# A change to a kernel

A Trainium2 kernel in raw Bass. Each change is traced through the code before it is run; then its result is given, and at the end why.

## The inputs

The reference program's inputs, by name, type and shape:

~~~text
L0_attn_a_x: float32 [1, 2048, 128]
L0_attn_a_W_qkv: float32 [128, 384]
L0_attn_a_q_scale: float32 [128]
L0_attn_a_k_scale: float32 [128]
L0_attn_a_W_out: float32 [128, 128]
L0_attn_b_key_w: float32 [128, 128]
L0_attn_b_key_b: float32 [128]
L0_attn_b_vq_w: float32 [256, 128]
L0_attn_b_out_w: float32 [128, 128]
L0_attn_b_out_b: float32 [128]
L0_ffn_W_r: float32 [128, 128]
L0_ffn_W_k: float32 [128, 128]
L0_ffn_W_v: float32 [128, 128]
L0_ffn_mu_r: float32 [128]
L0_ffn_mu_k: float32 [128]
L1_attn_a_Wq: float32 [128, 128]
L1_attn_a_Wk: float32 [128, 128]
L1_attn_a_Wv: float32 [128, 128]
L1_attn_a_Wo: float32 [128, 128]
L1_attn_a_gn_w: float32 [128]
L1_attn_a_gn_b: float32 [128]
L1_attn_b_Wq: float32 [128, 128]
L1_attn_b_Wk: float32 [128, 128]
L1_attn_b_Wv: float32 [128, 128]
L1_attn_b_Wo: float32 [128, 128]
L1_attn_b_gamma: float32 [128]
L1_attn_b_beta: float32 [128]
L1_attn_b_Wg1: float32 [128, 8]
L1_attn_b_Wg2: float32 [8, 128]
L1_ffn_gate_w: float32 [128, 8]
L1_ffn_w1: float32 [8, 128, 512]
L1_ffn_w2: float32 [8, 512, 128]
L1_ffn_w3: float32 [8, 128, 512]
~~~

## The kernel

This version passes the check below. Parts that the changes do not touch are left out, as marked.

~~~python
import concourse.bass as bass
from concourse import mybir
from contextlib import ExitStack
FP32 = mybir.dt.float32
BF16 = mybir.dt.bfloat16
ACT = mybir.ActivationFunctionType
ALU = mybir.AluOpType
AX = mybir.AxisListType
T = 2048
D = 128
H = 16
HD = D // H
P = 128
NT = T // P
CH = 512
NC = T // CH
TPC = CH // P
E = 8
F = 512
NF = F // P
PARTS = 3
KROWS = PARTS * PARTS * HD
GH = 4
NG = H // GH
NEG = -1.0e30
C_IDENT = 0
C_PICK = C_IDENT + P
C_HEAD = C_PICK + HD * P
C_RET = C_HEAD + P
C_LT = C_RET + 1
C_RANK = C_LT + 1
C_QMASK = C_RANK + E
C_KMASK = C_QMASK + P
C_F32 = C_KMASK + P
WEIGHTS = [("qkv", 3 * D), ("wout", D), ("wr", D), ("wk", D), ("wv", D), ("hk", D), ("hv", D), ("hq", D), ("ho", D),
           ("rq", D), ("rk", D), ("rv", D), ("ro", D), ("lq", D), ("lk", D), ("lv", D), ("lo", D), ("lg1", HD),
           ("gate", E)]
VECTORS = ["q_scale", "k_scale", "key_b", "mu_r", "mu_k", "gn_w", "gn_b", "gamma", "beta"]
LOADS = 4 + len(WEIGHTS) + len(VECTORS)
def build(nc, io):
    ctx = ExitStack()
    with ctx:
        def sb(name, shape, dt=FP32):
            return ctx.enter_context(nc.sbuf_tensor(name, shape, dt))
        stage_sems = []
        def sem(name):
            stage_sems.append(nc.alloc_semaphore(name=name))
            return stage_sems[-1]
        def end_stage():
            with nc.Block() as block:
                @block.gpsimd
                def _(pool):
                    nc.clear_and_free_semaphores(stage_sems)
            stage_sems.clear()
        x = sb("x", [P, NT, D])
        xn = sb("xn", [P, NT, D])
        xt = sb("xt", [P, 1 + T])
        xT = xt[:, 1:1 + T]
        cst = sb("cst", [P, C_F32])
        cstb = sb("cstb", [P, 3 * P], BF16)
        w = {}
        for name, width in WEIGHTS:
            w[name] = sb("w_" + name, [P, width])
        w["lg2"] = sb("w_lg2", [HD, D])
        vec = sb("vec", [P, len(VECTORS)])
        col = {name: vec[:, i:i + 1] for i, name in enumerate(VECTORS)}
        out_bias = sb("out_bias", [P, D])
        w1 = sb("w1", [P, E, F])
        w3 = sb("w3", [P, E, F])
        w2 = sb("w2", [P, E, NF, D])
        stats = sb("stats", [P, 2 * NT, 6])
        small = sb("small", [P, 10, 2 * NT])
        neghalf = sb("neghalf", [P, NT])
        arena = sb("arena", [P, 24 * 1024 + 8])
        ps = ctx.enter_context(nc.psum_tensor("ps", [P, 8, CH], FP32))
        ident = cst[:, C_IDENT:C_IDENT + P]
        pick = cst[:, C_PICK:C_PICK + HD * P].rearrange("p (e m) -> p e m", e=HD)
        head_mean = cst[:, C_HEAD:C_HEAD + P]
        rank = cst[:, C_RANK:C_RANK + E]
        identb, qmask, kmask = (cstb[:, i * P:(i + 1) * P] for i in range(3))
        q_parts = nc.dram_tensor("q_parts", [H, PARTS, HD, T], BF16, kind="Internal").ap()
        k_parts = nc.dram_tensor("k_parts", [H, 2 * PARTS - 1, HD, T], BF16, kind="Internal").ap()
        loaded = ctx.enter_context(nc.semaphore("loaded"))
        moe_loaded = ctx.enter_context(nc.semaphore("moe_loaded"))
        class Chain:
            def __init__(self, eng, s):
                self.eng, self.s, self.n = eng, s, 0
            def __call__(self, ins):
                self.n += 1
                ins.then_inc(self.s, 1)
                self.eng.wait_ge(self.s, self.n)
        class Norm:
            def __init__(self, name, src, dst, n, eps, banks=(0, 1)):
                self.src, self.dst, self.n, self.eps, self.banks = src, dst, n, eps, banks
                self.chain = sem(name + "_chain")
                self.var_ready = sem(name + "_var_ready")
                self.rstd_ready = sem(name + "_rstd_ready")
                self.normed = sem(name + "_normed")
                self.turned = sem(name + "_turned")
                self.out = sem(name + "_out")
            def vector(self, dve):
                n = self.n
                link = Chain(dve, self.chain)
                st = stats[:, 0:n, :]
                for t in range(n):
                    ins = nc.vector.bn_stats(st[:, t, :], self.src[:, t, :])
                link(ins)
                me, se, mo, so = st[:, :, 1], st[:, :, 2], st[:, :, 4], st[:, :, 5]
                mean, diff, m2, sq, var = (small[:, i, 0:n] for i in range(5))
                link(nc.vector.tensor_tensor(mean, me, mo, ALU.add))
                link(nc.vector.tensor_tensor(diff, me, mo, ALU.subtract))
                link(nc.vector.tensor_tensor(m2, se, so, ALU.add))
                link(nc.vector.tensor_tensor(sq, diff, diff, ALU.mult))
                link(nc.vector.tensor_scalar(mean, mean, 0.5, None, ALU.mult))
                link(nc.vector.tensor_scalar(m2, m2, 1.0 / D, self.eps, ALU.mult, ALU.add))
                nc.vector.scalar_tensor_tensor(out=var, in0=sq, scalar=0.25, in1=m2, op0=ALU.mult,
                                               op1=ALU.add).then_inc(self.var_ready, 1)
                for g in range(n // 4):
                    dve.wait_ge(self.rstd_ready, g + 1)
                    for t in range(4 * g, 4 * g + 4):
                        ins = nc.vector.tensor_scalar(self.dst[:, t, :], self.src[:, t, :], small[:, 0, t:t + 1],
                                                      small[:, 5, t:t + 1], ALU.subtract, ALU.mult)
                    ins.then_inc(self.normed, 1)
            def gpsimd(self, pool):
                pool.wait_ge(self.var_ready, 1)
                for g in range(self.n // 4):
                    nc.gpsimd.tensor_tensor(small[:, 5, 4 * g:4 * g + 4], small[:, 4, 4 * g:4 * g + 4],
                                            neghalf[:, 0:4], ALU.pow).then_inc(self.rstd_ready, 1)
            def tensor(self, pe):
# ... lines 130 to 143 left out
            def _(sp):
                sp.dma_start(x[:], io["x"].rearrange("a (t p) d -> p (a t) d", p=P)).then_inc(loaded, 16)
                sp.dma_start(cst[:], io["cst"]).then_inc(loaded, 16)
                for name, _ in WEIGHTS:
                    sp.dma_start(w[name][:], io[name]).then_inc(loaded, 16)
                sp.dma_start(w["lg2"][:], io["lg2"]).then_inc(loaded, 16)
                sp.dma_start(out_bias[:], io["out_b"].rearrange("(a n) -> a n", a=1).to_broadcast([P, D])).then_inc(loaded, 16)
                for i, name in enumerate(VECTORS):
                    sp.dma_start(vec[:, i:i + 1], io[name].rearrange("(n a) -> n a", a=1)).then_inc(loaded, 16)
                sp.wait_ge(loaded, 16 * LOADS)
            @block.vector
            def _(dve):
                nc.vector.memset(xt[:, 0:1], 0.0)
                nc.vector.memset(neghalf[:], -0.5)
                dve.wait_ge(loaded, 16 * LOADS)
                nc.vector.tensor_copy(identb, ident)
                nc.vector.tensor_copy(cstb[:, P:3 * P], cst[:, C_QMASK:C_QMASK + 2 * P])
        def load_experts():
            with nc.Block() as block:
                @block.sync
                def _(sp):
                    sp.dma_start(w1[:], io["w1"].rearrange("e h f -> h e f")).then_inc(moe_loaded, 16)
                    sp.dma_start(w3[:], io["w3"].rearrange("e h f -> h e f")).then_inc(moe_loaded, 16)
                    sp.dma_start(w2[:], io["w2"].rearrange("e (t f) h -> f e t h", f=P)).then_inc(moe_loaded, 16)
        def softmax_attention():
            QK = GH * T // 2
            Qs = [arena[:, 2 * b * QK:(2 * b + 1) * QK].bitcast(BF16).rearrange("p (j t) -> p j t", j=GH) for b in (0, 1)]
            Ks = [arena[:, (2 * b + 1) * QK:(2 * b + 2) * QK].bitcast(BF16).rearrange("p (j t) -> p j t", j=GH) for b in (0, 1)]
            at = 4 * QK
            probs = arena[:, at:at + 2 * GH * CH].rearrange("p (b j q) -> p b j q", b=2, j=GH)
# ... lines 174 to 176 left out
            feat = arena[:, 4 * NT * D:6 * NT * D].rearrange("p (s t) -> p s t", s=2)
            parts = arena[:, 6 * NT * D:9 * NT * D].bitcast(BF16).rearrange("p (s r t) -> p s r t", s=2, r=PARTS)
            rest = arena[:, 9 * NT * D:9 * NT * D + 2 * T].rearrange("p (s t) -> p s t", s=2)
            ctxt = xn
            with ExitStack() as mem:
                def own(name, shape, dt=FP32):
                    return mem.enter_context(nc.sbuf_tensor(name, shape, dt))
# ... lines 184 to 189 left out
                rec = own("rec", [P, 2, TPC, GH])
                mpart = own("mpart", [P, GH, TPC, NC])
                negmax = own("negmax", [P, 2, GH, TPC])
                mwide = own("mwide", [P, GH, P // GH], BF16)
                mparts = mwide[:, :, 0:PARTS * TPC].rearrange("p j (r t) -> p j r t", r=PARTS)
                ones = own("ones", [PARTS, T], BF16)
                mrow = own("mrow", [P, P], BF16)
                norm = Norm("a0", x, xn, NT, 1e-5)
                qkn_norm = Norm("a1", qk, qkn, 2 * NT, 1e-6, banks=(6, 7))
                projected = sem("a_projected")
                split_out = sem("a_split_out")
                v_out = sem("a_v_out")
                scaled = sem("a_scaled")
                with nc.Block() as block:
                    @block.vector
                    def _(dve):
                        dve.wait_ge(loaded, 16 * LOADS)
                        nc.vector.tensor_scalar(qscaled[:], col["q_scale"], float(HD) ** -0.5, None, ALU.mult).then_inc(scaled, 1)
                        norm.vector(dve)
                        for t in range(NT):
                            dve.wait_ge(projected, t + 1)
                            dve.wait_ge(split_out, t + 1)
                            nc.vector.tensor_copy(vaug[:, t, :, 0:HD],
                                                  ps[:, 2 + t % 4, 2 * D:3 * D].rearrange("p (h d) -> p h d", h=H)).then_inc(v_out, 1)
                    @block.gpsimd
                    def _(pool):
                        nc.gpsimd.memset(vaug[:, :, :, HD:HD + 1], 1.0)
                        norm.gpsimd(pool)
                    @block.tensor
                    def _(pe):
                        pe.wait_ge(loaded, 16 * LOADS)
                        norm.tensor(pe)
                        for t in range(NT):
                            pe.wait_ge(norm.out, t // TPC + 1)
                            if t >= 4:
                                pe.wait_ge(v_out, t - 3)
                            nc.tensor.matmul(ps[:, 2 + t % 4, 0:3 * D], xT[:, t * P:(t + 1) * P], w["qkv"][:],
                                             start=True, stop=True).then_inc(projected, 1)
                    @block.scalar
                    def _(act):
                        norm.scalar(act)
                        for t in range(NT):
                            act.wait_ge(projected, t + 1)
                            nc.scalar.copy(qk.rearrange("p (s t) d -> p s t d", s=2)[:, :, t, :],
                                           ps[:, 2 + t % 4, 0:2 * D].rearrange("p (s d) -> p s d", s=2)).then_inc(split_out, 1)
                high = sem("a_high")
                mid = sem("a_mid")
                rest_ready = sem("a_rest_ready")
                low = sem("a_low")
                stored = sem("a_stored")
                with nc.Block() as block:
                    @block.vector
                    def _(dve):
                        qkn_norm.vector(dve)
                        link = Chain(dve, sem("a_split_chain"))
                        for s in range(2):
                            for c in range(NC):
                                g = s * NC + c
                                o = slice(c * CH, (c + 1) * CH)
                                dve.wait_ge(high, g + 1)
                                nc.vector.tensor_tensor(rest[:, s, o], feat[:, s, o], parts[:, s, 0, o],
                                                        ALU.subtract).then_inc(rest_ready, 1)
                                dve.wait_ge(mid, g + 1)
                                nc.vector.tensor_tensor(parts[:, s, 2, o], rest[:, s, o], parts[:, s, 1, o],
                                                        ALU.subtract).then_inc(low, 1)
                    @block.gpsimd
                    def _(pool):
                        qkn_norm.gpsimd(pool)
                    @block.tensor
                    def _(pe):
                        qkn_norm.tensor(pe)
                    @block.scalar
                    def _(act):
                        act.wait_ge(scaled, 1)
                        for g in range(2 * NC):
                            s, c = g // NC, g % NC
                            o = slice(c * CH, (c + 1) * CH)
                            act.wait_ge(qkn_norm.turned, g + 1)
                            nc.scalar.mul(feat[:, s, o], ps[:, 6 + g % 2, :],
                                          qscaled[:, 0:1] if s == 0 else col["k_scale"]).then_inc(qkn_norm.out, 1)
                            act.wait_ge(qkn_norm.out, g + 1)
                            nc.scalar.copy(parts[:, s, 0, o], feat[:, s, o]).then_inc(high, 1)
                            act.wait_ge(rest_ready, g + 1)
                            nc.scalar.copy(parts[:, s, 1, o], rest[:, s, o]).then_inc(mid, 1)
                    @block.sync
                    def _(sp):
                        for s, dst, n in ((0, q_parts, PARTS), (1, k_parts, 2 * PARTS - 1)):
                            sp.wait_ge(low, NC * (s + 1))
                            for r in range(n):
                                sp.dma_start(dst[:, r],
                                             parts[:, s, r % PARTS, :]).then_inc(stored, 16)
                        sp.wait_ge(stored, 16 * (3 * PARTS - 1))
                STEPS = [(0, 0), (0, 1), (0, 2), (0, 3), (1, 3), (1, 2), (1, 1), (1, 0)]
                UNITS = [TPC * (c + 1) for _, c in STEPS]
                CHUNKS = [GH * TPC * (c + 1) for _, c in STEPS]
                NU, NM, NS = sum(UNITS), sum(CHUNKS), len(STEPS)
                u0 = [sum(UNITS[:k]) for k in range(NS + 1)]
                m0 = [sum(CHUNKS[:k]) for k in range(NS + 1)]
                stack_loaded = [sem("a_stack_a"), sem("a_stack_b")]
                ones_set = sem("a_ones_set")
                ones_loaded = sem("a_ones_loaded")
                vg_ready = sem("a_vg_ready")
                vg_zero = sem("a_vg_zero")
                s_ready = sem("a_s_ready")
                s_read = sem("a_s_read")
                max_split = sem("a_max_split")
                max_turned = sem("a_max_turned")
                max_row = sem("a_max_row")
                max_set = sem("a_max_set")
                st_ready = sem("a_st_ready")
                exp_done = sem("a_exp_done")
                pv_done = sem("a_pv_done")
                o_out = sem("a_o_out")
                o_turned = sem("a_o_turned")
                o_kept = sem("a_o_kept")
                link_sem = sem("a_link")
                ST, S, O, TR = 0, 4, 6, 7
                with nc.Block() as block:
                    @block.sync
                    def _(sp):
                        sp.wait_ge(ones_set, 1)
                        for b in (0, 1):
                            for j in range(GH):
                                sp.dma_start(Ks[b][KROWS:KROWS + PARTS, j, :], ones[:]).then_inc(ones_loaded, 16)
                        def load(g):
                            b = g % 2
                            for j in range(GH):
                                h = g * GH + j
                                sp.dma_start(Qs[b][0:KROWS, j, :], bass.AP(
                                    tensor=q_parts.tensor, offset=h * PARTS * HD * T,
                                    ap=[[0, PARTS], [T, PARTS * HD], [1, T]])).then_inc(stack_loaded[b], 16)
                                sp.dma_start(Ks[b][0:KROWS, j, :], bass.AP(
                                    tensor=k_parts.tensor, offset=h * (2 * PARTS - 1) * HD * T,
                                    ap=[[HD * T, PARTS], [T, PARTS * HD], [1, T]])).then_inc(stack_loaded[b], 16)
                        def set_maxima(i, k):
                            b, c = STEPS[k]
                            n = i * NS + k + 1
                            sp.wait_ge(max_row, n)
                            for j in range(GH):
                                sp.dma_start(Qs[b][KROWS:KROWS + PARTS, j, c * CH:(c + 1) * CH],
                                             mrow[j * P // GH:j * P // GH + PARTS * TPC, :]).then_inc(max_set, 16)
                            sp.wait_ge(max_set, 16 * GH * n)
                        load(0)
                        load(1)
                        for i in range(2):
                            for k in range(NS):
                                set_maxima(i, k)
                                if i == 0 and k == 4:
                                    sp.wait_ge(pv_done, u0[4])
                                    load(2)
                            if i == 0:
                                sp.wait_ge(pv_done, NU)
                                load(3)
                    @block.gpsimd
                    def _(pool):
                        nc.gpsimd.memset(ones[:], 1.0).then_inc(ones_set, 1)
                        nc.gpsimd.memset(vg, 0.0).then_inc(vg_zero, 1)
                        pool.wait_ge(vg_zero, 1)
                        for g in range(NG):
                            if g >= 2:
                                pool.wait_ge(pv_done, u0[4] if g == 2 else NU)
                            nc.gpsimd.tensor_copy(vg[:, g % 2, :, :, 0:HD + 1],
                                                  vaug[:, :, g * GH:(g + 1) * GH, :]).then_inc(vg_ready, 1)
                    def keep_values(dve, i, k):
                        b, c = STEPS[k]
                        dve.wait_ge(o_turned, i * NS + k + 1)
                        o = ps[:, TR, :].rearrange("p (t j m) -> p t j m", t=TPC, j=GH)
                        nc.vector.reciprocal(rec[:, k % 2], o[:, :, :, HD]).then_inc(link_sem, 1)
                        dve.wait_ge(link_sem, i * (5 * NS) + (5 * (k + 2) - 1 if k < NS - 1 else 5 * NS))
                        for t in range(TPC):
                            ins = nc.vector.tensor_tensor(
                                ctxt[:, c * TPC + t, bass.ds(i * (2 * GH * HD) + b * GH * HD, GH * HD)].rearrange("p (j d) -> p j d", j=GH),
                                o[:, t, :, 0:HD],
                                rec[:, k % 2, t].rearrange("p (j a) -> p j a", a=1).to_broadcast([P, GH, HD]), ALU.mult)
                        ins.then_inc(o_kept, 1)
                    @block.vector
                    def _(dve):
                        nc.vector.memset(mwide[:], 0.0)
                        with dve.Fori(0, 2) as i:
                            for k, (b, c) in enumerate(STEPS):
                                n = m0[k]
                                for t in range(TPC):
                                    for j in range(GH):
                                        for kc in range(c + 1):
                                            width = CH if kc < c else (t + 1) * P
                                            dve.wait_ge(s_ready, i * NM + n + 1)
                                            nc.vector.tensor_reduce(out=mpart[:, j, t, kc:kc + 1], in_=ps[:, S + n % 2, 0:width],
                                                                    axis=AX.X, op=ALU.max).then_inc(s_read, 1)
                                            n += 1
                                dve.wait_ge(s_read, i * NM + n)
                                base = i * (5 * NS) + max(0, 5 * k - 1)
                                m, r1 = negmax[:, 0], negmax[:, 1]
                                nc.vector.tensor_reduce(out=m, in_=mpart[:, :, :, 0:c + 1],
                                                        axis=AX.X, op=ALU.max, negate=True).then_inc(link_sem, 1)
                                dve.wait_ge(link_sem, base + 1)
                                if k >= 1:
                                    dve.wait_ge(max_turned, i * NS + k)
                                nc.vector.tensor_copy(mparts[:, :, 0, :], m).then_inc(link_sem, 1)
                                dve.wait_ge(link_sem, base + 2)
                                nc.vector.tensor_tensor(r1, m, mparts[:, :, 0, :], ALU.subtract).then_inc(link_sem, 1)
                                dve.wait_ge(link_sem, base + 3)
                                nc.vector.tensor_copy(mparts[:, :, 1, :], r1).then_inc(link_sem, 1)
                                dve.wait_ge(link_sem, base + 4)
                                nc.vector.tensor_tensor(mparts[:, :, 2, :], r1, mparts[:, :, 1, :], ALU.subtract).then_inc(max_split, 1)
                                if k >= 1:
                                    keep_values(dve, i, k - 1)
                            keep_values(dve, i, NS - 1)
                            dve.wait_ge(max_set, i * (16 * GH * NS) + 16 * GH * NS)
                    def rows_of_maxima(act, i, k):
                        act.wait_ge(max_turned, i * NS + k + 1)
                        if k >= 1:
                            act.wait_ge(max_set, i * (16 * GH * NS) + 16 * GH * k)
                        nc.scalar.copy(mrow[:], ps[:, TR, 0:P // 2].bitcast(BF16)).then_inc(max_row, 1)
                    @block.tensor
                    def _(pe):
                        def scores_for_max(i, k):
                            b, c = STEPS[k]
                            n = m0[k]
                            for t in range(TPC):
                                for j in range(GH):
                                    q = Qs[b][0:KROWS, j, (c * TPC + t) * P:(c * TPC + t + 1) * P]
                                    for kc in range(c + 1):
                                        diagonal = kc == c
                                        width = (t + 1) * P if diagonal else CH
                                        if n >= 2:
                                            pe.wait_ge(s_read, i * NM + n - 1)
                                        out = ps[:, S + n % 2, 0:width]
                                        ins = nc.tensor.matmul(out, q, Ks[b][0:KROWS, j, kc * CH:kc * CH + width],
                                                               start=True, stop=not diagonal)
                                        if diagonal:
                                            ins = nc.tensor.matmul(out[:, width - P:width], identb, qmask, start=False, stop=True)
                                        ins.then_inc(s_ready, 1)
                                        n += 1
                                        yield
                        def turn_maxima(i, k):
                            pe.wait_ge(max_split, i * NS + k + 1)
                            if k >= 1:
                                pe.wait_ge(o_kept, i * NS + k - 1)
                            nc.tensor.transpose(ps[:, TR, 0:P // 2].bitcast(BF16), mwide[:].rearrange("p j m -> p (j m)"),
                                                identb).then_inc(max_turned, 1)
                        def values(i, k, kt):
                            b, c = STEPS[k]
                            n = u0[k] + kt
                            off = max(0, (kt - c * TPC) * P)
                            pe.wait_ge(exp_done, i * (2 * NU) + 2 * n + 2)
                            if kt == 0 and k >= 1:
                                pe.wait_ge(o_out, i * NS + k)
                            for j in range(GH):
                                ins = nc.tensor.matmul(ps[32 * j:32 * j + 32, O, off:CH], vg[:, b, kt, j, :],
                                                       probs[:, n % 2, j, off:CH], start=kt == 0, stop=kt == UNITS[k] - 1)
                            ins.then_inc(pv_done, 1)
                        def turn_values(i, k):
                            pe.wait_ge(o_out, i * NS + k + 1)
                            if k >= 1:
                                pe.wait_ge(o_kept, i * NS + k)
                            if k + 1 < NS:
                                pe.wait_ge(max_row, i * NS + k + 2)
                            for t in range(TPC):
                                ins = nc.tensor.transpose(ps[:, TR, t * P:(t + 1) * P], osb[:, k % 2, t * P:(t + 1) * P], ident)
                            ins.then_inc(o_turned, 1)
                        pe.wait_ge(ones_loaded, 16 * 2 * GH)
                        pe.wait_ge(stack_loaded[0], 16 * 2 * GH)
                        with pe.Fori(0, 2) as i:
                            pe.wait_ge(stack_loaded[0], i * (16 * 2 * GH) + 16 * 2 * GH)
                            for _ in scores_for_max(i, 0):
                                pass
                            turn_maxima(i, 0)
                            for k, (b, c) in enumerate(STEPS):
                                if k == 3:
                                    pe.wait_ge(stack_loaded[1], i * (16 * 2 * GH) + 16 * 2 * GH)
                                pe.wait_ge(max_set, i * (16 * GH * NS) + 16 * GH * (k + 1))
                                pe.wait_ge(vg_ready, i * 2 + b + 1)
                                ahead = scores_for_max(i, k + 1) if k + 1 < NS else iter(())
                                todo = CHUNKS[k + 1] if k + 1 < NS else 0
                                given, slots = 0, 4 * UNITS[k]
                                def maxima(slot, given):
                                    while given * slots < todo * slot:
                                        next(ahead)
                                        given += 1
                                    return given
                                for kt in range(UNITS[k]):
                                    n = u0[k] + kt
                                    off = max(0, (kt - c * TPC) * P)
                                    diagonal = kt >= c * TPC
                                    for pair in range(2):
                                        if n >= 1:
                                            pe.wait_ge(exp_done, i * (2 * NU) + 2 * n - 1 + pair)
                                        for j in (2 * pair, 2 * pair + 1):
                                            ins = nc.tensor.matmul(ps[:, ST + j, off:CH],
                                                                   Ks[b][0:KROWS + PARTS, j, kt * P:(kt + 1) * P],
                                                                   Qs[b][0:KROWS + PARTS, j, c * CH + off:(c + 1) * CH],
                                                                   start=True, stop=not diagonal)
                                            if diagonal:
                                                ins = nc.tensor.matmul(ps[:, ST + j, off:off + P], identb, kmask, start=False, stop=True)
                                        ins.then_inc(st_ready, 1)
                                        given = maxima(4 * kt + 1 + pair, given)
                                    if kt >= 1:
                                        values(i, k, kt - 1)
                                    given = maxima(4 * kt + 4, given)
                                if k + 1 < NS:
                                    for _ in ahead:
                                        pass
                                values(i, k, UNITS[k] - 1)
                                if k + 1 < NS:
                                    turn_maxima(i, k + 1)
                                turn_values(i, k)
                            pe.wait_ge(s_read, i * NM + NM)
                            pe.wait_ge(exp_done, i * (2 * NU) + 2 * NU)
                            pe.wait_ge(o_kept, i * NS + NS)
                    @block.scalar
                    def _(act):
                        with act.Fori(0, 2) as i:
                            for k, (b, c) in enumerate(STEPS):
                                if k == 0:
                                    rows_of_maxima(act, i, 0)
                                for kt in range(UNITS[k]):
                                    n = u0[k] + kt
                                    off = max(0, (kt - c * TPC) * P)
                                    if n >= 2:
                                        act.wait_ge(pv_done, i * NU + n - 1)
                                    for pair in range(2):
                                        act.wait_ge(st_ready, i * (2 * NU) + 2 * n + pair + 1)
                                        nc.scalar.activation(probs[:, n % 2, 2 * pair:2 * pair + 2, off:CH],
                                                             ps[:, ST + 2 * pair:ST + 2 * pair + 2, off:CH], ACT.Exp).then_inc(exp_done, 1)
                                act.wait_ge(pv_done, i * NU + u0[k + 1])
                                nc.scalar.copy(osb[:, k % 2, :], ps[:, O, :]).then_inc(o_out, 1)
                                if k + 1 < NS:
                                    rows_of_maxima(act, i, k + 1)
                            act.wait_ge(o_kept, i * NS + NS)
                            act.wait_ge(max_set, i * (16 * GH * NS) + 16 * GH * NS)
                project_out("a_out", ctxt, w["wout"], None)
        def project_out(name, src, weight, source_norm):
            turned = sem(name + "_turned")
            copied = sem(name + "_copied")
            product = sem(name + "_product")
            added = sem(name + "_added")
            with nc.Block() as block:
                @block.tensor
                def _(pe):
                    for g in range(NC):
                        if g >= 2:
                            pe.wait_ge(copied, g - 1)
                        for t in range(TPC):
                            ins = nc.tensor.transpose(ps[:, g % 2, t * P:(t + 1) * P], src[:, g * TPC + t, :], ident)
                        ins.then_inc(turned, 1)
                    for g in range(NC):
                        pe.wait_ge(copied, g + 1)
                        if g >= 2:
                            pe.wait_ge(added, g - 1)
                        for t in range(TPC):
                            ins = nc.tensor.matmul(ps[:, 2 + g % 2, t * P:(t + 1) * P],
                                                   xT[:, (g * TPC + t) * P:(g * TPC + t + 1) * P], weight[:], start=True, stop=True)
                        ins.then_inc(product, 1)
                @block.scalar
                def _(act):
                    for g in range(NC):
                        act.wait_ge(turned, g + 1)
                        nc.scalar.copy(xT[:, g * CH:(g + 1) * CH], ps[:, g % 2, :]).then_inc(copied, 1)
                @block.vector
                def _(dve):
                    for g in range(NC):
                        dve.wait_ge(product, g + 1)
                        xs = x[:, g * TPC:(g + 1) * TPC, :].rearrange("p t d -> p (t d)")
                        nc.vector.tensor_tensor(xs, ps[:, 2 + g % 2, :], xs, ALU.add).then_inc(added, 1)
        def channel_mix(name):
            xr = arena[:, 0:T]
            xk = arena[:, T:2 * T]
            diff = arena[:, 2 * T:3 * T]
            rk = arena[:, 3 * T:4 * T]
            ka = arena[:, 4 * T:5 * T]
            r = arena[:, 5 * T:6 * T]
            rv = arena[:, 6 * T:7 * T]
            norm = Norm(name, x, xn, NT, 1e-5)
            differed = sem(name + "_differed")
            mixed_r = sem(name + "_mixed_r")
            k_ready = sem(name + "_k_ready")
            k_relu = sem(name + "_k_relu")
            k_squared = sem(name + "_k_squared")
            r_ready = sem(name + "_r_ready")
            r_out = sem(name + "_r_out")
            v_ready = sem(name + "_v_ready")
            gated = sem(name + "_gated")
            with nc.Block() as block:
                @block.vector
                def _(dve):
                    norm.vector(dve)
                    for c in range(NC):
                        o = slice(c * CH, (c + 1) * CH)
                        dve.wait_ge(differed, c + 1)
                        nc.vector.scalar_tensor_tensor(out=xk[:, o], in0=diff[:, o], scalar=col["mu_k"], in1=xt[:, o],
                                                       op0=ALU.mult, op1=ALU.add)
                        nc.vector.scalar_tensor_tensor(out=xr[:, o], in0=diff[:, o], scalar=col["mu_r"], in1=xt[:, o],
                                                       op0=ALU.mult, op1=ALU.add).then_inc(mixed_r, 1)
                    for c in range(NC):
                        o = slice(c * CH, (c + 1) * CH)
                        dve.wait_ge(v_ready, c + 1)
                        dve.wait_ge(r_out, c + 1)
                        nc.vector.tensor_tensor(rv[:, o], ps[:, 6 + c % 2, :], r[:, o], ALU.mult).then_inc(gated, 1)
                        dve.wait_ge(gated, c + 1)
                        xs = x[:, c * TPC:(c + 1) * TPC, :].rearrange("p t d -> p (t d)")
                        nc.vector.tensor_tensor(xs, rv[:, o], xs, ALU.add)
                @block.gpsimd
                def _(pool):
                    norm.gpsimd(pool)
                    for c in range(NC):
                        pool.wait_ge(norm.out, c + 1)
                        nc.gpsimd.tensor_tensor(diff[:, c * CH:(c + 1) * CH], xT[:, c * CH:(c + 1) * CH],
                                                xt[:, c * CH:(c + 1) * CH], ALU.subtract).then_inc(differed, 1)
                    for c in range(NC):
                        o = slice(c * CH, (c + 1) * CH)
                        pool.wait_ge(k_relu, c + 1)
                        nc.gpsimd.tensor_tensor(ka[:, o], rk[:, o], rk[:, o], ALU.mult).then_inc(k_squared, 1)
                @block.scalar
                def _(act):
                    norm.scalar(act)
                    for c in range(NC):
                        o = slice(c * CH, (c + 1) * CH)
                        act.wait_ge(k_ready, c + 1)
                        nc.scalar.activation(rk[:, o], ps[:, 2 + c % 2, :], ACT.Relu).then_inc(k_relu, 1)
                        act.wait_ge(r_ready, c + 1)
                        nc.scalar.activation(r[:, o], ps[:, 4 + c % 2, :], ACT.Sigmoid).then_inc(r_out, 1)
                @block.tensor
                def _(pe):
                    norm.tensor(pe)
                    def value(c):
                        pe.wait_ge(k_squared, c + 1)
                        if c >= 2:
                            pe.wait_ge(gated, c - 1)
                        for t in range(TPC):
                            ins = nc.tensor.matmul(ps[:, 6 + c % 2, t * P:(t + 1) * P],
                                                   ka[:, c * CH + t * P:c * CH + (t + 1) * P], w["wv"][:], start=True, stop=True)
                        ins.then_inc(v_ready, 1)
                    for c in range(NC):
                        pe.wait_ge(mixed_r, c + 1)
                        if c >= 2:
                            pe.wait_ge(k_relu, c - 1)
                        nc.tensor.matmul(ps[:, 2 + c % 2, :], w["wk"][:], xk[:, c * CH:(c + 1) * CH],
                                         start=True, stop=True).then_inc(k_ready, 1)
                        if c >= 2:
                            pe.wait_ge(r_out, c - 1)
                        for t in range(TPC):
                            ins = nc.tensor.matmul(ps[:, 4 + c % 2, t * P:(t + 1) * P],
                                                   xr[:, c * CH + t * P:c * CH + (t + 1) * P], w["wr"][:], start=True, stop=True)
                        ins.then_inc(r_ready, 1)
                        if c >= 1:
                            value(c - 1)
                    value(NC - 1)
        def linear_attention(name, kind):
            wq, wk, wv = {"gated": ("hq", "hk", "hv"), "retention": ("rq", "rk", "rv"), "lightning": ("lq", "lk", "lv")}[kind]
            at = [0]
            def take(words):
                at[0] += words
                return arena[:, at[0] - words:at[0]]
# ... lines 643 to 675 left out
            with nc.Block() as block:
                @block.gpsimd
                def _(pool):
                    wvT = w[wv][:].rearrange("p (h e) -> p h e", e=HD)
                    for e in range(HD):
                        nc.gpsimd.tensor_copy(vrep[:, e], wvT[:, :, e:e + 1].to_broadcast([P, H, HD])).then_inc(rep_ready, 1)
                    if kind == "gated":
                        nc.gpsimd.tensor_scalar(negb, col["key_b"], -1.0, None, ALU.mult).then_inc(rep_ready, 1)
                    norm.gpsimd(pool)
                    for c in range(NC):
                        for e in range(HD):
                            n = c * HD + e
                            pool.wait_ge(scanned, n + 1)
                            if e == 0:
                                pool.wait_ge(kq_out, 2 * c + 2)
                                if c >= 1:
                                    pool.wait_ge(summed, c)
                            nc.gpsimd.tensor_tensor(z[:, e, :], state[:, c % 2, e, :], q[:, c % 2, :], ALU.mult).then_inc(z_ready, 1)
                def add(dve, c):
                    dve.wait_ge(summed, c + 1)
# ... lines 696 to 700 left out
                def _(dve):
                    norm.vector(dve)
                    for c in range(NC):
                        for e in range(HD):
                            n = c * HD + e
                            if kind == "lightning":
                                dve.wait_ge(v_out, n + 1)
                                v_in = vs[:, n % 2, :]
                            else:
                                dve.wait_ge(v_ready, n + 1)
                                v_in = ps[:, 4 + n % 2, :]
                            dve.wait_ge(kq_out, 2 * c + 1)
                            nc.vector.tensor_tensor(upd[:, n % 2, :], v_in, k[:, c % 2, :], ALU.mult).then_inc(upd_ready, 1)
                            dve.wait_ge(upd_ready, n + 1)
                            if c >= 2:
                                dve.wait_ge(z_ready, n - 2 * HD + 1)
                            if c >= 1:
                                dve.wait_ge(scanned, n - HD + 1)
                            a = dec[:, c % 2, :] if kind == "gated" else \
                                cst[:, C_RET if kind == "retention" else C_LT:][:, 0:1].to_broadcast([P, CH])
                            nc.vector.tensor_tensor_scan(
                                out=state[:, c % 2, e, :], data0=a, data1=upd[:, n % 2, :],
                                initial=0.0 if c == 0 else state[:, 1 - c % 2, e, CH - 1:CH],
                                op0=ALU.mult, op1=ALU.add).then_inc(scanned, 1)
                        if kind == "gated" and c >= 1:
                            add(dve, c - 1)
                    if kind == "gated":
                        add(dve, NC - 1)
# ... lines 729 to 822 left out
                def _(sp):
                    if kind == "gated":
                        for e in range(HD):
                            sp.dma_start(orep[:, e, :], bass.AP(tensor=io["ho"].tensor, offset=e * D,
                                                                ap=[[HD * D, H], [0, HD], [1, D]])).then_inc(orep_loaded, 16)
# ... lines 828 to 831 left out
        def retention_out(name, y, z):
# ... lines 833 to 845 left out
            with nc.Block() as block:
                @block.vector
                def _(dve):
                    link = Chain(dve, link_sem)
                    for c in range(NC):
                        ins = nc.vector.bn_stats(st[:, c, :], y[:, c * CH:(c + 1) * CH])
                    link(ins)
                    nc.vector.bn_aggr(mv, st.rearrange("p c s -> p (c s)")).then_inc(stat_ready, 1)
                    dve.wait_ge(head_mean_ready, 1)
                    link(nc.vector.tensor_copy(sc[:, 0:1], ps[:, 0, 0:1]))
                    link(nc.vector.tensor_tensor(dev[:, 0:1], mv[:, 0:1], sc[:, 0:1], ALU.subtract))
                    link(nc.vector.tensor_tensor(dev[:, 1:2], dev[:, 0:1], dev[:, 0:1], ALU.mult))
                    nc.vector.tensor_tensor(dev[:, 2:3], dev[:, 1:2], mv[:, 1:2], ALU.add).then_inc(dev_ready, 1)
                    dve.wait_ge(head_var_ready, 1)
                    nc.vector.tensor_scalar(sc[:, 1:2], ps[:, 1, 0:1], 1e-5, None, ALU.add).then_inc(var_ready, 1)
                    dve.wait_ge(rstd_ready, 1)
                    link(nc.vector.tensor_tensor(sc[:, 3:4], sc[:, 2:3], col["gn_w"], ALU.mult))
                    for c in range(NC):
                        o = slice(c * CH, (c + 1) * CH)
                        link(nc.vector.tensor_scalar(yn[:, o], y[:, o], sc[:, 0:1], sc[:, 3:4], ALU.subtract, ALU.mult))
                        nc.vector.tensor_scalar(yn[:, o], yn[:, o], col["gn_b"], None, ALU.add).then_inc(normed, 1)
                    for c in range(NC):
                        dve.wait_ge(product, c + 1)
                        xs = x[:, c * TPC:(c + 1) * TPC, :].rearrange("p t d -> p (t d)")
                        nc.vector.tensor_tensor(xs, ps[:, 2 + c % 2, :], xs, ALU.add).then_inc(added, 1)
                @block.gpsimd
                def _(pool):
                    pool.wait_ge(var_ready, 1)
                    nc.gpsimd.tensor_tensor(sc[:, 2:3], sc[:, 1:2], neghalf[:, 0:1], ALU.pow).then_inc(rstd_ready, 1)
                @block.tensor
                def _(pe):
                    pe.wait_ge(stat_ready, 1)
                    nc.tensor.matmul(ps[:, 0, 0:1], head_mean, mv[:, 0:1], start=True, stop=True).then_inc(head_mean_ready, 1)
                    pe.wait_ge(dev_ready, 1)
                    nc.tensor.matmul(ps[:, 1, 0:1], head_mean, dev[:, 2:3], start=True, stop=True).then_inc(head_var_ready, 1)
                    for c in range(NC):
                        pe.wait_ge(normed, c + 1)
                        if c >= 2:
                            pe.wait_ge(added, c - 1)
                        for t in range(TPC):
                            ins = nc.tensor.matmul(ps[:, 2 + c % 2, t * P:(t + 1) * P],
                                                   yn[:, c * CH + t * P:c * CH + (t + 1) * P], w["ro"][:], start=True, stop=True)
                        ins.then_inc(product, 1)
        def lightning_out(name, y, gate):
# ... lines 890 to 893 left out
            with nc.Block() as block:
                @block.vector
                def _(dve):
                    norm.vector(dve)
                    for c in range(NC):
                        o = slice(c * CH, (c + 1) * CH)
                        dve.wait_ge(norm.turned, c + 1)
                        nc.vector.tensor_scalar(xT[:, o], ps[:, c % 2, :], col["gamma"], col["beta"], ALU.mult, ALU.add).then_inc(norm.out, 1)
                        dve.wait_ge(norm.out, c + 1)
                        nc.vector.tensor_tensor(xT[:, o], xT[:, o], gate[:, o], ALU.mult).then_inc(gated, 1)
                    for c in range(NC):
                        dve.wait_ge(product, c + 1)
                        xs = x[:, c * TPC:(c + 1) * TPC, :].rearrange("p t d -> p (t d)")
                        nc.vector.tensor_tensor(xs, ps[:, 2 + c % 2, :], xs, ALU.add).then_inc(added, 1)
                @block.gpsimd
                def _(pool):
                    norm.gpsimd(pool)
                @block.tensor
                def _(pe):
                    norm.tensor(pe)
                    for c in range(NC):
                        pe.wait_ge(gated, c + 1)
                        if c >= 2:
                            pe.wait_ge(added, c - 1)
                        for t in range(TPC):
                            ins = nc.tensor.matmul(ps[:, 2 + c % 2, t * P:(t + 1) * P],
                                                   xT[:, c * CH + t * P:c * CH + (t + 1) * P], w["lo"][:], start=True, stop=True)
                        ins.then_inc(product, 1)
        def experts(name):
            at = [0]
            def take(words):
                at[0] += words
                return arena[:, at[0] - words:at[0]]
# ... lines 927 to 940 left out
            with nc.Block() as block:
                @block.vector
                def _(dve):
                    norm.vector(dve)
                    link = Chain(dve, link_sem)
                    def wide(a):
                        return a.to_broadcast([P, NT, E])
# ... lines 948 to 996 left out
                    down(E - 1, NC - 1)
                @block.gpsimd
                def _(pool):
                    norm.gpsimd(pool)
                @block.scalar
                def _(act):
                    norm.scalar(act)
                    for k in (1, 2):
                        act.wait_ge(exp_in, k)
                        nc.scalar.activation(ex, t0, ACT.Exp).then_inc(exp_out, 1)
                    for n in range(E * NC * NF):
                        act.wait_ge(up_ready, n + 1)
                        if n >= 2:
                            act.wait_ge(hid_ready, n - 1)
                        nc.scalar.activation(act_a[:, n % 2, :], ps[:, 2 + n % 2, :], ACT.Silu).then_inc(silu_out, 1)
# ... lines 1012 to 1063 left out
            def _(sp):
                sp.dma_start(io["out"].rearrange("a (t p) d -> p (a t) d", p=P), x[:]).then_inc(x_stored, 16)
                sp.wait_ge(x_stored, 16)
# ... lines 1067 to 1083 left out
def kernel(**inputs):
# ... lines 1085 to 1104 left out
    for name, v in given.items():
        v = np.ascontiguousarray(v)
        arrays["in_" + name] = v
        io[name] = nc.dram_tensor("in_" + name, v.shape, mybir.dt.from_np(v.dtype), kind="ExternalInput").ap()
    io["out"] = nc.dram_tensor("out_x", (1, T, D), FP32, kind="ExternalOutput").ap()
# ... lines 1110 to 1113 left out
~~~

## The check

Each version is built for the chip and then run in the instruction-level simulator with its race detector on. The run must end, and the outputs must be finite and agree with the reference within bounds. A version can fail by a data race, a semaphore race, a deadlock, NaN or inf, wrong values, a read of memory that it has not written, or a refusal by the build. The simulator fills memory that was never written with NaN and refuses most reads of bytes that still belong to an earlier tile.

## Change 1, to the kernel above

~~~diff
--- before.py
+++ after.py
@@ -20,6 +20,7 @@
 NF = F // P
 PARTS = 3
 KROWS = PARTS * PARTS * HD
+MROW = 96
 GH = 4
 NG = H // GH
 NEG = -1.0e30
@@ -287,6 +288,7 @@
                 m0 = [sum(CHUNKS[:k]) for k in range(NS + 1)]
                 stack_loaded = [sem("a_stack_a"), sem("a_stack_b")]
                 ones_set = sem("a_ones_set")
+                cleared = [sem("a_cleared_q"), sem("a_cleared_k")]
                 ones_loaded = sem("a_ones_loaded")
                 vg_ready = sem("a_vg_ready")
                 vg_zero = sem("a_vg_zero")
@@ -308,9 +310,10 @@
                     @block.sync
                     def _(sp):
                         sp.wait_ge(ones_set, 1)
+                        sp.wait_ge(cleared[1], 2)
                         for b in (0, 1):
                             for j in range(GH):
-                                sp.dma_start(Ks[b][KROWS:KROWS + PARTS, j, :], ones[:]).then_inc(ones_loaded, 16)
+                                sp.dma_start(Ks[b][MROW:MROW + PARTS, j, :], ones[:]).then_inc(ones_loaded, 16)
                         def load(g):
                             b = g % 2
                             for j in range(GH):
@@ -326,9 +329,10 @@
                             n = i * NS + k + 1
                             sp.wait_ge(max_row, n)
                             for j in range(GH):
-                                sp.dma_start(Qs[b][KROWS:KROWS + PARTS, j, c * CH:(c + 1) * CH],
+                                sp.dma_start(Qs[b][MROW:MROW + PARTS, j, c * CH:(c + 1) * CH],
                                              mrow[j * P // GH:j * P // GH + PARTS * TPC, :]).then_inc(max_set, 16)
                             sp.wait_ge(max_set, 16 * GH * n)
+                        sp.wait_ge(cleared[0], 2)
                         load(0)
                         load(1)
                         for i in range(2):
@@ -342,6 +346,9 @@
                                 load(3)
                     @block.gpsimd
                     def _(pool):
+                        for b in (0, 1):
+                            nc.gpsimd.memset(Ks[b][64:P].bitcast(FP32), 0.0).then_inc(cleared[1], 1)
+                            pool.wait_ge(cleared[1], b + 1)
                         nc.gpsimd.memset(ones[:], 1.0).then_inc(ones_set, 1)
                         nc.gpsimd.memset(vg, 0.0).then_inc(vg_zero, 1)
                         pool.wait_ge(vg_zero, 1)
@@ -364,6 +371,8 @@
                         ins.then_inc(o_kept, 1)
                     @block.vector
                     def _(dve):
+                        for b in (0, 1):
+                            nc.vector.memset(Qs[b][64:P].bitcast(FP32), 0.0).then_inc(cleared[0], 1)
                         nc.vector.memset(mwide[:], 0.0)
                         with dve.Fori(0, 2) as i:
                             for k, (b, c) in enumerate(STEPS):
@@ -407,14 +416,14 @@
                             n = m0[k]
                             for t in range(TPC):
                                 for j in range(GH):
-                                    q = Qs[b][0:KROWS, j, (c * TPC + t) * P:(c * TPC + t + 1) * P]
+                                    q = Qs[b][0:MROW, j, (c * TPC + t) * P:(c * TPC + t + 1) * P]
                                     for kc in range(c + 1):
                                         diagonal = kc == c
                                         width = (t + 1) * P if diagonal else CH
                                         if n >= 2:
                                             pe.wait_ge(s_read, i * NM + n - 1)
                                         out = ps[:, S + n % 2, 0:width]
-                                        ins = nc.tensor.matmul(out, q, Ks[b][0:KROWS, j, kc * CH:kc * CH + width],
+                                        ins = nc.tensor.matmul(out, q, Ks[b][0:MROW, j, kc * CH:kc * CH + width],
                                                                start=True, stop=not diagonal)
                                         if diagonal:
                                             ins = nc.tensor.matmul(out[:, width - P:width], identb, qmask, start=False, stop=True)
@@ -448,6 +457,7 @@
                                 ins = nc.tensor.transpose(ps[:, TR, t * P:(t + 1) * P], osb[:, k % 2, t * P:(t + 1) * P], ident)
                             ins.then_inc(o_turned, 1)
                         pe.wait_ge(ones_loaded, 16 * 2 * GH)
+                        pe.wait_ge(cleared[0], 2)
                         pe.wait_ge(stack_loaded[0], 16 * 2 * GH)
                         with pe.Fori(0, 2) as i:
                             pe.wait_ge(stack_loaded[0], i * (16 * 2 * GH) + 16 * 2 * GH)
@@ -476,8 +486,8 @@
                                             pe.wait_ge(exp_done, i * (2 * NU) + 2 * n - 1 + pair)
                                         for j in (2 * pair, 2 * pair + 1):
                                             ins = nc.tensor.matmul(ps[:, ST + j, off:CH],
-                                                                   Ks[b][0:KROWS + PARTS, j, kt * P:(kt + 1) * P],
-                                                                   Qs[b][0:KROWS + PARTS, j, c * CH + off:(c + 1) * CH],
+                                                                   Ks[b][:, j, kt * P:(kt + 1) * P],
+                                                                   Qs[b][:, j, c * CH + off:(c + 1) * CH],
                                                                    start=True, stop=not diagonal)
                                             if diagonal:
                                                 ins = nc.tensor.matmul(ps[:, ST + j, off:off + P], identb, kmask, start=False, stop=True)
~~~

### Trace

1. The hunks in order.
 - New constant `MROW = 96`. `KROWS` is 3*3*8 = 72.
 - New list `cleared`, two semaphores: [0] for Qs, [1] for Ks.
 - Sync: a wait for `cleared[1]` at 2. The ones DMA goes to Ks rows 96:99 instead of 72:75.
 - Sync: the maxima DMA goes to Qs rows 96:99. A wait for `cleared[0]` at 2 stands before `load(0)`.
 - Pool: zero memsets of `Ks[b][64:P]` as FP32, each with an increment and an own wait.
 - Vector: zero memsets of `Qs[b][64:P]`, two increments.
 - TensorE: `scores_for_max` contracts over rows 0:96. It also gains a wait for `cleared[0]` at 2, and the ST matmul contracts over all 128 rows.

2. Layout. QK = 4*2048/2 = 4096 words. Qs[0] is arena words 0:4096, Ks[0] 4096:8192, Qs[1] 8192:12288, Ks[1] 12288:16384. `at` = 16384, so `probs` takes words 16384:20480. The memsets end at word 16384. Does one touch `probs`? No: `at = 4 * QK` closes that. The views `vg`, `vaug`, `qk` and `qkn` are defined in omitted lines. The printed loads already fill words 0:16384 on partitions 0:72, so a full-partition tensor live there would already be overwritten.

3. Operand form. Each Qs[b] is [128, 4, 2048] BF16, contiguous along the partition. `[64:P].bitcast(FP32)` gives [64, 4, 1024], 4096 words from byte 0, 16384, 32768 or 49152 of the arena. All are multiples of 4. Partitions come from dim 0 with a one-row step, starting at 64 and ending at 127. GpSimd and VectorE both may write SBUF. The cast widens a BF16 view back to FP32; the last dim of 2048 is even, and the underlying tensor is FP32. The printed code only shows the narrowing direction, so a small uncertainty remains about the helper, with no visible reason for refusal.

4. Does a memset erase data that has to stay? Rows 64:72 belong to the loads. Sync runs `wait_ge(ones_set, 1)`, `wait_ge(cleared[1], 2)`, the eight ones DMAs, `wait_ge(cleared[0], 2)`, then `load(0)` and `load(1)`. Both memsets of each tensor are complete before any load is issued. Rows 96:99 of Ks are zeroed before the ones land, by the `cleared[1]` wait. Rows 96:99 of Qs are zeroed before the first `set_maxima`, which comes later still on sync.

5. Does a memset race with the block before? There, `parts` occupies words 12288:18432 and is read by the store DMAs. Sync ends that block with `sp.wait_ge(stored, 16 * (3 * PARTS - 1))`, which is 16*8 = 128, for 3 + 5 = 8 DMAs. All of them have landed before sync leaves the block. The other engines' reads of `feat`, `rest` and `qkn` belong to the closed block. The memsets need the same block-boundary ordering that the ones DMA needs. Vector starting early inside the new block is possible only if `nc.Block()` does not join engines. The kernel's printed hand-overs across blocks, such as `ctxt` written by Vector and then transposed in `project_out` with no semaphore, rest on that join. The question closes on it.

6. Semaphore values. `cleared[1]` gets increments only from Pool: memset b=0 gives 1 and Pool waits for 1; memset b=1 gives 2 and Pool waits for 2. Sync waits for 2, the total. `cleared[0]` gets two increments only from Vector; sync and TensorE wait for 2, the total. No wait sits at a partial value that different producers could meet. The semaphores are compute ones, incremented by 1. Both are outside the `Fori` bodies, so no second trip adds to them. They sit in `stage_sems` like their neighbours.

7. Deadlock? Pool's first waits depend only on its own memsets. Vector's memsets precede any wait. Sync therefore proceeds, `ones_loaded` reaches 16*8 = 128 and `stack_loaded[0]` reaches 128 with 4*2 DMAs. TensorE waits for 128, 2 and 128. No cycle arises.

8. TensorE has no direct wait for `cleared[1]`. Is a read of Ks rows 72:96 ordered after Pool? The ones DMAs are issued only after sync saw `cleared[1]` at 2, and TensorE has `pe.wait_ge(ones_loaded, 16 * 2 * GH)`, the full count of all eight. Per the Trainium skill's DMA page, the full increment means all data landed. The chain Pool, sync, DMA, TensorE is complete. For Qs there is the direct wait.

9. `scores_for_max(0, 0)`: t=0, j=0, kc=0, width 128. It reads Qs[0] rows 0:96 and Ks[0] rows 0:96. Rows 0:72 are loaded, rows 72:96 are zero on both sides. The added products are 0*0, so the sum is unchanged and no NaN enters. Does this read meet a maxima DMA? While step k runs, `ahead` computes step k+1 and sync may be writing Qs rows 96:99. The slice `0:MROW` stops at row 95, so there is no overlap. Ks row 96, holding ones, stays out as well, so the maximum is that of the raw scores.

10. ST matmul, k=0, kt=0: all 128 rows. Rows 96:99 hold Ks = 1 and Qs = the three parts of the negated maximum, guarded by `pe.wait_ge(max_set, i * (16 * GH * NS) + 16 * GH * (k + 1))`, 64 at the first step. Rows 99:128 are zero in both, since the memset range ends at P. The value equals the earlier 75-row product. The columns read, c*512+off to (c+1)*512, are those `set_maxima` wrote for the same (b, c). The source has 12 partitions by 128, the destination 3 by 512, the same 1536 elements in the same order.

11. Middle trip: i=0, k=4, sync waits for `pv_done` at u0[4] = 4+8+12+16 = 40, then `load(2)` rewrites Qs[0] and Ks[0] rows 0:72. All ST and maximum reads of b=0 precede those values, and the rows involved are the old ones. Rows 72:96 and 99:128 are never written again, so the zeros survive through `load(3)`.

12. Second trip, i=1: `set_maxima(1, 0)` rewrites Qs[0] rows 96:99, columns 0:512. The last reader was step 0 of i=0. Sync waits for `max_row` at 9, far past it. For k=7 (b=1, c=0), the write at i=1 follows sync's earlier wait for `pv_done` at NU. The move from row 72 to row 96 changes no ordering.

13. PSUM shapes stay: the outputs are 128 partitions by at most 512 FP32, one bank. K = 96 and K = 128 from partition 0 fit the array. Start and stop flags are untouched, and the `identb` matmuls still accumulate over the same columns. On Vector, `memset(mwide)` follows two memsets of disjoint memory. SBUF does not grow.

14. Forecast: no fault was found. The riskiest new access is TensorE's read of Ks rows 72:96 and 99:128 with no direct wait for Pool's memset. It is closed by `sp.wait_ge(cleared[1], 2)` ahead of the ones DMAs together with `pe.wait_ge(ones_loaded, 16 * 2 * GH)`. The remaining doubt is the widening `bitcast`. The version should pass.

Verdict before the run: it passes the check (chance of passing: 88 in 100).

### Result

The version passed the check.

## Why change 1 passed

A near version failed with a data race:

~~~text
RaceCondition: Serialization hazard (Pool instruction with Q7 core 0 writing SBUF partitions 64-79 then Pool instruction with Q7 core 4 writing SBUF partitions 64-79): the earlier instruction is Pool instruction #20 and engine Pool is only synchronized with Pool instructions through #18 when the current instruction issues; two Q7 cores both reading, or both writing, the same 16 SBUF partitions at the same time can corrupt data and hang the Pool engine (seen on trn2 hardware). Make the Pool engine wait for the earlier instruction's completion before it issues the current one.
Earlier instruction:
[cut]
~~~

From that version to this one:

~~~diff
--- before.py
+++ after.py
@@ -349,4 +349,5 @@
                         for b in (0, 1):
                             nc.gpsimd.memset(Ks[b][64:P].bitcast(FP32), 0.0).then_inc(cleared[1], 1)
+                            pool.wait_ge(cleared[1], b + 1)
                         nc.gpsimd.memset(ones[:], 1.0).then_inc(ones_set, 1)
                         nc.gpsimd.memset(vg, 0.0).then_inc(vg_zero, 1)
~~~

The easiest place to break is the Pool queue. `Ks[b][64:P]` starts at partition 64, so Q7 core 0 writes 64-79 (the message says so), while an operand that starts at 0 and spans all partitions gives 64-79 to core 4. The Trainium skill's GPSIMD page states that consecutive Pool instructions are no barrier between Q7 cores.

The line that keeps it right is `pool.wait_ge(cleared[1], b + 1)`. After the second memset it waits for 2, so both Ks memsets are complete before Pool issues the next instructions.

The near version differs by that line alone. The message blames core 0, then core 4, both writing 64-79, with instruction #20 unsynchronized. The pair is likely a Ks memset and `nc.gpsimd.memset(vg, 0.0)`, whose layout is not printed. `ones` has only 3 partitions, and `pool.wait_ge(vg_zero, 1)` comes too late. The rule comes from the message: two cores writing the same 16 partitions at once is a hazard, without any shared bytes. The wait after the first memset separates two operands that both start at 64, which share one core map.

The moved rows also hold: both operands are zero in 72:96 and 99:128.

On a chip. No chip run of this version is shown, and a pass in the simulator leaves that open.

The trace in hindsight. The forecast was right. Steps 4, 8, 9 and 10 carry the value argument: zeros land before loads and reads, and the ones and maxima meet at rows 96:99. Two supporting remarks are false, though neither changes a conclusion. Step 5 says `ctxt` is handed to `project_out` with no semaphore, but TensorE ends each `Fori` trip with `pe.wait_ge(o_kept, i * NS + NS)`. Step 9 says sync may be writing rows 96:99 while `ahead` runs, but TensorE waits for `max_set` of step k first, and the next maxima DMA needs `turn_maxima(i, k + 1)`, which comes after `ahead` is used up. Rechecked: u0[4] = 40, 8 store DMAs give 128, and 12 by 128 equals 3 by 512.

The gap is the Pool hazard. Step 6 records that Pool waits for 1 and then for 2, but only as semaphore values; step 7 uses them only against deadlock. Step 14 ranks TensorE's read as riskiest, while the near version broke between two Pool instructions. The pass settles the widening `bitcast` doubt of step 3 for the build. Steps 2 and 5 leaned on left-out view definitions and on an assumed join of `nc.Block()`.

To carry over. When a change adds a Pool memset on a partition slice that does not start at 0, map the Q7 cores from its start partition and check for a Pool wait or an explicit drain that covers its completion before a Pool instruction with another start writes the same 16 partitions, even in different bytes.
